# Attention exponentials kept in the score bank and the channel-softmax intermediates moved into the gram bank

A Trainium2 kernel in raw Bass, reviewed for correctness before it was run.

## The reference

~~~python
import numpy as np
import jax
import jax.numpy as jnp
def _softmax(x, axis=-1):
    return jax.nn.softmax(x, axis=axis)
def _gelu(x):
    return jax.nn.gelu(x, approximate=True)
def _silu(x):
    return jax.nn.silu(x)
def _sigmoid(x):
    return jax.nn.sigmoid(x)
def _layernorm(x, axis=-1, eps=1e-5):
    m = jnp.mean(x, axis=axis, keepdims=True)
    v = jnp.var(x, axis=axis, keepdims=True)
    return (x - m) / jnp.sqrt(v + eps)
def _scatter_add(tgt, idx, src, axis=0):
    return tgt.at[idx].add(src)
def _segment_sum(src, seg, n):
    return jax.ops.segment_sum(src, seg, n)
kernel_name = 'mk_conv_seq_d1_conv_nchw256_f40d03'
def setup_inputs(seed: int = 0):
    np.random.seed(seed)
    _w = jnp.asarray
    def _rec_inputs():
        import jax
        import jax.numpy as jnp
        _gk = jax.random.key(seed)
        x = 7.22e-05 + 1 * jax.random.normal(jax.random.fold_in(_gk, 1), (16, 256, 64, 32), jnp.float32)
        return x
    x = _rec_inputs()
    def _L0_conv_setup():
        import jax, jax.numpy as jnp
        import numpy as np
        B, C, H, W = (16, 256, 64, 32)
        HID = C // 8
        NEG = -9000000000000000.0
        def _spatial_adj(h, w):
            ii, jj = np.meshgrid(np.arange(h), np.arange(w), indexing='ij')
            pi, pj = (ii.reshape(-1), jj.reshape(-1))
            di = np.abs(pi[:, None] - pi[None, :])
            dj = np.abs(pj[:, None] - pj[None, :])
            return (di <= 1) & (dj <= 1) & ~((di == 0) & (dj == 0))
        def _channel_adj(c):
            i = np.arange(c)
            return np.abs(i[:, None] - i[None, :]) == 1
        def _bn_relu(y, g, b, m, v):
            inv = g / jnp.sqrt(v + 1e-05)
            return jax.nn.relu(y * inv[:, None, None] + (b - m * inv)[:, None, None])
        key = jax.random.key(seed)
        ks = jax.random.split(key, 12)
        return {'x': jax.random.normal(ks[0], (B, C, H, W), dtype=jnp.float32), 'wa': jax.random.normal(ks[1], (HID, C), dtype=jnp.float32) * 0.05, 'ga': jax.random.uniform(ks[2], (HID,), dtype=jnp.float32) + 0.5, 'ba': jax.random.normal(ks[3], (HID,), dtype=jnp.float32) * 0.1, 'ma': jnp.zeros((HID,), dtype=jnp.float32), 'va': jnp.ones((HID,), dtype=jnp.float32), 'ws': jax.random.normal(ks[4], (HID, C), dtype=jnp.float32) * 0.05, 'gs': jax.random.uniform(ks[5], (HID,), dtype=jnp.float32) + 0.5, 'bs': jax.random.normal(ks[6], (HID,), dtype=jnp.float32) * 0.1, 'ms': jnp.zeros((HID,), dtype=jnp.float32), 'vs': jnp.ones((HID,), dtype=jnp.float32), 'gama': jax.random.uniform(ks[7], (1,), dtype=jnp.float32)}
    _L0_conv_all = _L0_conv_setup()
    _L0_conv_in = {k: v for k, v in _L0_conv_all.items() if k in ('wa', 'ga', 'ba', 'ma', 'va', 'ws', 'gs', 'bs', 'ms', 'vs', 'gama', )}
    del _L0_conv_all
    return {
        "x": x,
        "L0_conv_wa": _L0_conv_in["wa"],
        "L0_conv_ga": _L0_conv_in["ga"],
        "L0_conv_ba": _L0_conv_in["ba"],
        "L0_conv_ma": _L0_conv_in["ma"],
        "L0_conv_va": _L0_conv_in["va"],
        "L0_conv_ws": _L0_conv_in["ws"],
        "L0_conv_gs": _L0_conv_in["gs"],
        "L0_conv_bs": _L0_conv_in["bs"],
        "L0_conv_ms": _L0_conv_in["ms"],
        "L0_conv_vs": _L0_conv_in["vs"],
        "L0_conv_gama": _L0_conv_in["gama"],
    }
def reference(x, L0_conv_wa, L0_conv_ga, L0_conv_ba, L0_conv_ma, L0_conv_va, L0_conv_ws, L0_conv_gs, L0_conv_bs, L0_conv_ms, L0_conv_vs, L0_conv_gama):
    import jax
    import jax.numpy as jnp
    def _L0_conv_ref(x, wa, ga, ba, ma, va, ws, gs, bs, ms, vs, gama):
        import jax, jax.numpy as jnp
        import numpy as np
        B, C, H, W = (16, 256, 64, 32)
        HID = C // 8
        NEG = -9000000000000000.0
        def _spatial_adj(h, w):
            ii, jj = np.meshgrid(np.arange(h), np.arange(w), indexing='ij')
            pi, pj = (ii.reshape(-1), jj.reshape(-1))
            di = np.abs(pi[:, None] - pi[None, :])
            dj = np.abs(pj[:, None] - pj[None, :])
            return (di <= 1) & (dj <= 1) & ~((di == 0) & (dj == 0))
        def _channel_adj(c):
            i = np.arange(c)
            return np.abs(i[:, None] - i[None, :]) == 1
        def _bn_relu(y, g, b, m, v):
            inv = g / jnp.sqrt(v + 1e-05)
            return jax.nn.relu(y * inv[:, None, None] + (b - m * inv)[:, None, None])
        b, c, h, w = x.shape
        n = h * w
        adj = jnp.asarray(_spatial_adj(h, w))
        cadj = jnp.asarray(_channel_adj(c))
        alpha = _bn_relu(jnp.einsum('bchw,oc->bohw', x, wa), ga, ba, ma, va)
        sigma = _bn_relu(jnp.einsum('bchw,oc->bohw', x, ws), gs, bs, ms, vs)
        xf = x.reshape(b, c, n)
        af = alpha.reshape(b, -1, n)
        sf = sigma.reshape(b, -1, n)
        att = jnp.einsum('bkn,bkm->bnm', af, sf)
        att = jax.nn.softmax(jnp.where(adj, att, NEG), axis=2)
        h_s = jnp.einsum('bnm,bcm->bcn', att, xf).reshape(b, c, h, w)
        Gc = jnp.einsum('bcn,bdn->bcd', xf, xf)
        catt = jax.nn.softmax(jnp.where(cadj, Gc, NEG), axis=2)
        h_p = jnp.einsum('bcd,bdn->bcn', catt, xf).reshape(b, c, h, w)
        h_prime = jax.nn.elu(h_s + h_p)
        return (1.0 - gama) * x + gama * h_prime
    def _gn(v, G=32, eps=1e-5):
        B_, C_, H_, W_ = v.shape
        g = v.reshape(B_, G, C_ // G, H_, W_)
        m = jnp.mean(g, axis=(2, 3, 4), keepdims=True)
        s = jnp.var(g, axis=(2, 3, 4), keepdims=True)
        return ((g - m) / jnp.sqrt(s + eps)).reshape(v.shape)
    def _ln_c(v, eps=1e-6):
        m = jnp.mean(v, axis=1, keepdims=True)
        s = jnp.var(v, axis=1, keepdims=True)
        return (v - m) / jnp.sqrt(s + eps)
    def _ln_t(v, eps=1e-5):
        m = jnp.mean(v, axis=-1, keepdims=True)
        s = jnp.var(v, axis=-1, keepdims=True)
        return (v - m) / jnp.sqrt(s + eps)
    def _to_tokens(v):
        B_, C_, H_, W_ = v.shape
        return v.reshape(B_, C_, H_ * W_).transpose(0, 2, 1)
    def _from_tokens(t, like):
        B_, C_, H_, W_ = like.shape
        return t.transpose(0, 2, 1).reshape(B_, C_, H_, W_)
    x = _L0_conv_ref(x, L0_conv_wa, L0_conv_ga, L0_conv_ba, L0_conv_ma, L0_conv_va, L0_conv_ws, L0_conv_gs, L0_conv_bs, L0_conv_ms, L0_conv_vs, L0_conv_gama)
    return x
_drawn_inputs = setup_inputs
def setup_inputs(seed=0):
    import zlib
    import numpy as np
    out = dict(_drawn_inputs(seed))
    spreads = {'L0_conv_ma': (0.0, 0.1),
     'L0_conv_va': (1.0, 0.6),
     'L0_conv_ms': (0.0, 0.3),
     'L0_conv_vs': (1.0, 0.594)}
    factors = {}
    for name, (base, spread) in spreads.items():
        noise = np.random.default_rng([zlib.crc32(name.encode()), seed]).standard_normal(out[name].shape)
        drawn = base * np.exp(spread * noise) if base else spread * noise
        out[name] = jnp.asarray(drawn.astype(out[name].dtype))
    for name, factor in factors.items():
        out[name] = (out[name] * factor).astype(out[name].dtype)
    return out
~~~

## The kernel before

This version passed the check below.

~~~python
from contextlib import ExitStack
import concourse.bass as bass
from concourse import mybir
B, C, H, W = 16, 256, 64, 32
HID = C // 8
P = 128
HALF = C // P
N = H * W
QUARTERS = P // HID
QR = H // QUARTERS
QN = QR * W
WIN = 4 * W
KEYS = WIN // 2
GROUPS = N // WIN
GQ = GROUPS // QUARTERS
STEPS = B * QUARTERS
XBUFS = 3
BLENDS = 4
NEG = -9000000000000000.0
BAND = HID + 1
SHIFT = 64
EDGE, HALO = 128, 384
SPREAD = 112
NEARS = 4 * 16
C_ID, C_DOWN = 0, P
C_BAND = 2 * P
C_END = C_BAND + 3 * BAND
C_MASK = C_END + 4
MASKS = 6 * WIN
C_ALL = C_MASK + MASKS
V_GAMA = 8
def graph_attention(nc, x, w_t, vectors, constants, out):
    fp32, bf16 = mybir.dt.float32, mybir.dt.bfloat16
    ALU = mybir.AluOpType
    ACT = mybir.ActivationFunctionType
    AX = mybir.AxisListType
    x_img = x.rearrange("b (p h) r w -> b p h (r w)", h=HALF)
    out_img = out.rearrange("b (p h) r w -> b p h (r w)", h=HALF)
    ctx = ExitStack()
    with ctx:
        def sb(name, shape, dt=fp32):
            return ctx.enter_context(nc.sbuf_tensor(name, shape, dt))
        def bank(name):
            return ctx.enter_context(nc.psum_tensor(name, [P, 512], fp32))
        def sem(name):
            return ctx.enter_context(nc.semaphore(name))
        xs = [sb(f"x{j}", [P, HALF, N + 2 * W]) for j in range(XBUFS)]
        near = [sb(f"near{j}", [P, HALF, N]) for j in range(2)]
        upper = [sb(f"upper{j}", [P, GROUPS + 1, C]) for j in range(2)]
        const = sb("const", [P, C_ALL])
        ident_b = sb("ident_b", [P, P], bf16)
        mask_b = sb("mask_b", [P, MASKS], bf16)
        wt = sb("wt", [P, HALF, 2 * HID])
        vec = sb("vec", [P, 9])
        bn = sb("bn", [P, 8, 2])
        mix = sb("mix", [P, 2])
        query = [sb(f"query{j}", [P, QN]) for j in range(2)]
        key = [sb(f"key{j}", [P, QN + 2 * W]) for j in range(2)]
        neg_max = [sb(f"neg_max{i}", [P, GQ]) for i in range(2)]
        row_sum = [sb(f"row_sum{i}", [P, GQ]) for i in range(2)]
        row_inv = [sb(f"row_inv{i}", [P, GQ]) for i in range(2)]
        probs = [sb(f"probs{i}", [P, GQ, WIN]) for i in range(2)]
        probs_t = [sb(f"probs_t{i}", [P, GQ * P]) for i in range(2)]
        band = sb("band", [P, 3, BAND])
        gram = sb("gram", [P, 3])
        gram_e = sb("gram_e", [P, 2, 2])
        pair_max = sb("pair_max", [P, 2])
        gram_d = sb("gram_d", [P, 2, 2])
        gram_x = sb("gram_x", [P, 2, 2])
        pair_sum = sb("pair_sum", [P, 2])
        pair_inv = sb("pair_inv", [P, 2])
        catt = sb("catt", [P, 2, 2])
        elu = [sb(f"elu{i}", [P, HALF, QN]) for i in range(2)]
        blend = [sb(f"blend{i}", [P, HALF, QN]) for i in range(BLENDS)]
        xp = bank("xp")
        score = bank("score")
        et = bank("et")
        gb = bank("gb")
        z = [[bank(f"z{i}{h}") for h in range(HALF)] for i in range(2)]
        const_in = sem("const_in")
        ident_in = sem("ident_in")
        x_in = [[sem(f"x_in{j}{q}") for q in range(QUARTERS)] for j in range(XBUFS)]
        near_in = [[sem(f"near_in{j}{q}") for q in range(QUARTERS)] for j in range(2)]
        stored = [sem(f"stored{i}") for i in range(BLENDS)]
        pads_done = sem("pads_done")
        near_zero = sem("near_zero")
        casts_done = sem("casts_done")
        bn_step = sem("bn_step")
        bn_var = sem("bn_var")
        bn_root = sem("bn_root")
        bn_done = sem("bn_done")
        z_open = sem("z_open")
        xt_done = sem("xt_done")
        xt_out = sem("xt_out")
        query_done = sem("query_done")
        query_out = sem("query_out")
        key_done = sem("key_done")
        key_out = sem("key_out")
        halo_done = sem("halo_done")
        halo_out = sem("halo_out")
        score_done = sem("score_done")
        max_done = sem("max_done")
        exp_done = sem("exp_done")
        inv_done = sem("inv_done")
        norm_done = sem("norm_done")
        pt_done = sem("pt_done")
        pt_out = sem("pt_out")
        gram_done = sem("gram_done")
        gram_step = sem("gram_step")
        gram_side = sem("gram_side")
        shift_done = sem("shift_done")
        gram_ready = sem("gram_ready")
        gram_exp = sem("gram_exp")
        catt_done = sem("catt_done")
        product_done = sem("product_done")
        mix_done = sem("mix_done")
        z_half = sem("z_half")
        z_done = sem("z_done")
        ez_done = sem("ez_done")
        elu_done = sem("elu_done")
        gama_done = sem("gama_done")
        keep_done = sem("keep_done")
        blend_done = sem("blend_done")
        block = ctx.enter_context(nc.Block())
        ident = const[:, C_ID:C_ID + P]
        slots = range(-QUARTERS, STEPS + 3)
        def real(s):
            return 0 <= s < STEPS
        def cols(q):
            return slice(W + q * QN, W + (q + 1) * QN)
        @block.sync
        def _(sp):
            def load_x(b, q):
                if b >= XBUFS:
                    s = (b - XBUFS) * QUARTERS + q
                    sp.wait_ge(halo_done, b - XBUFS + 1)
                    sp.wait_ge(product_done, 2 * s + 2)
                    sp.wait_ge(keep_done, s + 1)
                    sp.wait_ge(near_in[(b - XBUFS) % 2][q], NEARS * ((b - XBUFS) // 2 + 1))
                sp.dma_start(xs[b % XBUFS][:, :, cols(q)], x_img[b][:, :, q * QN:(q + 1) * QN])\
                    .then_inc(x_in[b % XBUFS][q], 16)
            def build_near(b, q):
                sp.wait_ge(x_in[b % XBUFS][q], 16 * (b // XBUFS + 1))
                if b >= 2:
                    sp.wait_ge(mix_done, 2 * ((b - 2) * QUARTERS + q) + 2)
                j, signal = b % 2, near_in[b % 2][q]
                xb = xs[b % XBUFS]
                for lo, hi in ((0, SPREAD), (SPREAD, P - 1)):
                    sp.dma_start(near[j][lo + 1:hi + 1, 0, q * QN:(q + 1) * QN], xb[lo:hi, 1, cols(q)]).then_inc(signal, 16)
                    sp.dma_start(near[j][lo:hi, 1, q * QN:(q + 1) * QN], xb[lo + 1:hi + 1, 0, cols(q)]).then_inc(signal, 16)
            def store(s):
                sp.wait_ge(blend_done, s + 1)
                q = s % QUARTERS
                sp.dma_start(out_img[s // QUARTERS, :, :, q * QN:(q + 1) * QN], blend[s % BLENDS][:, :, :])\
                    .then_inc(stored[s % BLENDS], 16)
            sp.dma_start(const[:, 0:C_BAND], constants[:, 0:C_BAND]).then_inc(ident_in, 16)
            load_x(0, 0)
            sp.dma_start(vec[:, :], vectors).then_inc(const_in, 16)
            sp.dma_start(wt[:, :, :], w_t).then_inc(const_in, 16)
            for q in range(1, QUARTERS):
                load_x(0, q)
            sp.dma_start(const[:, C_BAND:], constants[:, C_BAND:]).then_inc(const_in, 16)
            sp.wait_ge(near_zero, 2)
            for t in slots:
                b, q = t // QUARTERS, t % QUARTERS
                if b + 2 < B:
                    load_x(b + 2, q)
                if b + 1 < B:
                    build_near(b + 1, q)
                if real(t - 3):
                    store(t - 3)
            for i in range(BLENDS):
                sp.wait_ge(stored[i], 16 * (STEPS // BLENDS))
        @block.gpsimd
        def _(pool):
            def keep_x(s):
                b, q = s // QUARTERS, s % QUARTERS
                if s == 0:
                    pool.wait_ge(bn_var, 1)
                pool.wait_ge(x_in[b % XBUFS][q], 16 * (b // XBUFS + 1))
                if s >= BLENDS:
                    pool.wait_ge(stored[s % BLENDS], 16 * (s // BLENDS))
                nc.gpsimd.tensor_scalar(blend[s % BLENDS][:, :, :], xs[b % XBUFS][:, :, cols(q)], mix[:, 0:1], mix[:, 1:2],
                                        ALU.mult, ALU.add).then_inc(keep_done, 1)
            def add_elu(s):
                pool.wait_ge(keep_done, s + 1)
                pool.wait_ge(gama_done, s + 1)
                nc.gpsimd.tensor_tensor(blend[s % BLENDS][:, :, :], elu[s % 2][:, :, :], blend[s % BLENDS][:, :, :],
                                        ALU.add).then_inc(blend_done, 1)
            for j in range(XBUFS):
                nc.gpsimd.memset(xs[j][:, :, 0:W], 0.0).then_inc(pads_done, 1)
                nc.gpsimd.memset(xs[j][:, :, W + N:], 0.0).then_inc(pads_done, 1)
            for j in range(2):
                nc.gpsimd.memset(near[j][:, :, :], 0.0).then_inc(near_zero, 1)
            for t in slots:
                if real(t - 1):
                    keep_x(t - 1)
                if real(t - 3):
                    add_elu(t - 3)
        @block.scalar
        def _(act):
            def move_xt(b, q, i):
                g = GQ * q + 2 * i
                act.wait_ge(xt_done, 2 * QUARTERS * b + 2 * q + i + 1)
                if b >= 2:
                    act.wait_ge(z_done, (b - 2) * QUARTERS + q + 1)
                nc.scalar.activation(upper[b % 2][:, g:g + 2, :], xp[:, :].rearrange("p (v c) -> p v c", v=2),
                                     ACT.Copy).then_inc(xt_out, 1)
            def move_query(b):
                act.wait_ge(query_done, b + 1)
                nc.scalar.activation(query[b % 2][:, :], gb[:, :], ACT.Relu, bias=bn[:, 7, 0:1], scale=bn[:, 6, 0:1])\
                    .then_inc(query_out, 1)
            def move_key(b):
                act.wait_ge(key_done, b + 1)
                nc.scalar.activation(key[b % 2][:, W:W + QN], gb[:, :], ACT.Relu, bias=bn[:, 7, 1:2],
                                     scale=bn[:, 6, 1:2]).then_inc(key_out, 1)
            def move_halo(b):
                act.wait_ge(halo_done, b + 1)
                nc.scalar.activation(key[b % 2][:, :].rearrange("p (r w) -> p r w", w=W)[:, 0:QR + 2:QR + 1, :],
                                     gb[:, HALO:HALO + 2 * W].rearrange("p (r w) -> p r w", w=W), ACT.Relu,
                                     bias=bn[:, 7, 1:2], scale=bn[:, 6, 1:2]).then_inc(halo_out, 1)
                if b >= 2:
                    act.wait_ge(z_done, (b - 1) * QUARTERS)
                nc.scalar.activation(upper[b % 2][0:KEYS, GROUPS, :], gb[0:KEYS, EDGE:EDGE + C], ACT.Copy)\
                    .then_inc(halo_out, 1)
            def exp_scores(s):
                act.wait_ge(max_done, s + 1)
                if s >= 2:
                    act.wait_ge(pt_done, s - 1)
                for v in range(GQ):
                    last = nc.scalar.activation(probs[s % 2][:, v, :], score[:, v * WIN:(v + 1) * WIN], ACT.Exp,
                                                bias=neg_max[s % 2][:, v:v + 1], accum_out=row_sum[s % 2][:, v:v + 1])
                last.then_inc(exp_done, 1)
            def exp_gram(b):
                act.wait_ge(gram_ready, b + 1)
                nc.scalar.activation(gram_x[:, :, :], gram_d[:, :, :], ACT.Exp).then_inc(gram_exp, 1)
            def weigh_own(s, h):
                b, q = s // QUARTERS, s % QUARTERS
                act.wait_ge(catt_done, b + 1)
                if s < 2:
                    act.wait_ge(z_open, 1)
                if s >= 2:
                    act.wait_ge(elu_done, 2 * (s - 2) + h + 1)
                nc.scalar.activation(z[s % 2][h][:, :], xs[b % XBUFS][:, 1 - h, cols(q)], ACT.Identity,
                                     scale=catt[:, h, 1 - h:2 - h], bias=1.0).then_inc(product_done, 1)
            def exp_z(s, h):
                act.wait_ge(z_done, s + 1)
                if s >= 2:
                    act.wait_ge(blend_done, s - 1)
                nc.scalar.activation(elu[s % 2][:, h, :], z[s % 2][h][:, :], ACT.Exp, bias=-1.0)\
                    .then_inc(ez_done, 1)
            def times_gama(s):
                act.wait_ge(elu_done, 2 * s + 2)
                nc.scalar.activation(elu[s % 2][:, :, :], elu[s % 2][:, :, :], ACT.Identity,
                                     scale=vec[:, V_GAMA:V_GAMA + 1]).then_inc(gama_done, 1)
            act.wait_ge(bn_var, 1)
            nc.scalar.activation(bn[:, 1, :], bn[:, 0, :], ACT.Sqrt).then_inc(bn_root, 1)
            act.wait_ge(bn_done, 1)
            for t in slots:
                b, q = t // QUARTERS, t % QUARTERS
                for h in range(HALF):
                    if real(t - 3):
                        exp_z(t - 3, h)
                if b + 1 < B:
                    move_xt(b + 1, q, 0)
                if q == 2 and b + 1 < B:
                    move_query(b + 1)
                if q == 3 and b + 1 < B:
                    move_key(b + 1)
                if real(t - 3):
                    times_gama(t - 3)
                if q == 1 and 0 <= b < B:
                    exp_gram(b)
                if real(t):
                    exp_scores(t)
                if b + 1 < B:
                    move_xt(b + 1, q, 1)
                if q == 3 and b + 1 < B:
                    move_halo(b + 1)
                for h in range(HALF):
                    if real(t - 1):
                        weigh_own(t - 1, h)
        @block.vector
        def _(dve):
            steps = [0]
            def chain(ins):
                steps[0] += 1
                ins.then_inc(bn_step, 1)
                dve.wait_ge(bn_step, steps[0])
            gram_steps = [0]
            def then(ins):
                gram_steps[0] += 1
                ins.then_inc(gram_step, 1)
                dve.wait_ge(gram_step, gram_steps[0])
            def maxima(s):
                dve.wait_ge(score_done, s + 1)
                nc.vector.reduce_max(neg_max[s % 2][:, :], score[:, :].rearrange("p (v m) -> p v m", m=WIN), AX.X,
                                     negate=True).then_inc(max_done, 1)
            def normalise(s):
                dve.wait_ge(exp_done, s + 1)
                nc.vector.reciprocal(row_inv[s % 2][:, :], row_sum[s % 2][:, :]).then_inc(inv_done, 1)
                dve.wait_ge(inv_done, s + 1)
                nc.vector.tensor_tensor(probs[s % 2][:, :, :], probs[s % 2][:, :, :],
                                        row_inv[s % 2][:, :].unsqueeze(2).to_broadcast([P, GQ, WIN]),
                                        ALU.mult).then_inc(norm_done, 1)
            def move_probs(s):
                dve.wait_ge(pt_done, s + 1)
                if s >= 2:
                    dve.wait_ge(z_done, s - 1)
                nc.vector.tensor_copy(probs_t[s % 2][:, :], et[:, :]).then_inc(pt_out, 1)
            def mix_channels(s, h):
                b, q = s // QUARTERS, s % QUARTERS
                dve.wait_ge(near_in[b % 2][q], NEARS * (b // 2 + 1))
                dve.wait_ge(product_done, 2 * s + h + 1)
                zh = z[s % 2][h]
                nc.vector.scalar_tensor_tensor(zh[:, :], near[b % 2][:, h, q * QN:(q + 1) * QN], catt[:, h, h:h + 1],
                                               zh[:, :], ALU.mult, ALU.add).then_inc(mix_done, 1)
            def elu_out(s, h):
                dve.wait_ge(ez_done, 2 * s + h + 1)
                nc.vector.scalar_tensor_tensor(elu[s % 2][:, h, :], elu[s % 2][:, h, :], 1.0, z[s % 2][h][:, :],
                                               ALU.min, ALU.max).then_inc(elu_done, 1)
            def gram_pick(b):
                dve.wait_ge(gram_done, b + 1)
                then(nc.vector.tensor_tensor(band[:, :, :], const[:, C_BAND:C_BAND + 3 * BAND]
                                             .rearrange("p (l k) -> p l k", l=3),
                                             gb[:, 0:BAND].unsqueeze(1).to_broadcast([P, 3, BAND]),
                                             ALU.mult))
                nc.vector.reduce_sum(gram[:, :], band[:, :, :], AX.X).then_inc(gram_side, 1)
            def gram_softmax_in(b):
                dve.wait_ge(gram_side, b + 1)
                flat = gram_e[:, :, :].rearrange("p s l -> p (s l)")
                nc.vector.tensor_tensor(flat[:, 0:3], gram[:, :], const[:, C_END:C_END + 3], ALU.add)
                dve.wait_ge(shift_done, b + 1)
                then(nc.vector.tensor_tensor(flat[:, 3:4], gb[:, SHIFT:SHIFT + 1], const[:, C_END + 3:C_END + 4],
                                             ALU.add))
                then(nc.vector.reduce_max(pair_max[:, :], gram_e[:, :, :], AX.X))
                nc.vector.tensor_tensor(gram_d[:, :, :], gram_e[:, :, :],
                                        pair_max[:, :].unsqueeze(2).to_broadcast([P, 2, 2]),
                                        ALU.subtract).then_inc(gram_ready, 1)
            def gram_softmax_out(b):
                dve.wait_ge(gram_exp, b + 1)
                then(nc.vector.reduce_sum(pair_sum[:, :], gram_x[:, :, :], AX.X))
                then(nc.vector.reciprocal(pair_inv[:, :], pair_sum[:, :]))
                nc.vector.tensor_tensor(catt[:, :, :], gram_x[:, :, :],
                                        pair_inv[:, :].unsqueeze(2).to_broadcast([P, 2, 2]),
                                        ALU.mult).then_inc(catt_done, 1)
            dve.wait_ge(ident_in, 16)
            nc.vector.tensor_copy(ident_b[:, :], ident).then_inc(casts_done, 1)
            dve.wait_ge(const_in, 48)
            nc.vector.tensor_copy(mask_b[:, :], const[:, C_MASK:C_MASK + MASKS]).then_inc(casts_done, 1)
            part = vec[:, 0:8].rearrange("p (s n) -> p n s", s=2)
            chain(nc.vector.tensor_scalar(bn[:, 0, :], part[:, 3, :], 1e-5, None, ALU.add))
            nc.vector.tensor_scalar(mix[:, 0:1], vec[:, 8:9], -1.0, 1.0, ALU.mult, ALU.add)
            nc.vector.tensor_scalar(mix[:, 1:2], vec[:, 8:9], -1.0, None, ALU.mult).then_inc(bn_var, 1)
            dve.wait_ge(bn_root, 1)
            chain(nc.vector.reciprocal(bn[:, 2, :], bn[:, 1, :]))
            chain(nc.vector.tensor_tensor(bn[:, 3, :], bn[:, 0, :], bn[:, 2, :], ALU.mult))
            chain(nc.vector.tensor_tensor(bn[:, 4, :], bn[:, 1, :], bn[:, 3, :], ALU.add))
            chain(nc.vector.tensor_scalar(bn[:, 3, :], bn[:, 4, :], 0.5, None, ALU.mult))
            chain(nc.vector.reciprocal(bn[:, 5, :], bn[:, 3, :]))
            chain(nc.vector.tensor_tensor(bn[:, 6, :], part[:, 0, :], bn[:, 5, :], ALU.mult))
            chain(nc.vector.tensor_tensor(bn[:, 2, :], part[:, 2, :], bn[:, 6, :], ALU.mult))
            nc.vector.tensor_tensor(bn[:, 7, :], part[:, 1, :], bn[:, 2, :], ALU.subtract).then_inc(bn_done, 1)
            for t in slots:
                b, q = t // QUARTERS, t % QUARTERS
                for h in range(HALF):
                    if real(t - 3):
                        elu_out(t - 3, h)
                if q == 1 and 0 <= b < B:
                    gram_softmax_in(b)
                if real(t):
                    maxima(t)
                if real(t - 1):
                    move_probs(t - 1)
                if q == 1 and 0 <= b < B:
                    gram_softmax_out(b)
                if q == 0 and 0 <= b < B:
                    gram_pick(b)
                if real(t):
                    normalise(t)
                for h in range(HALF):
                    if real(t - 1):
                        mix_channels(t - 1, h)
        @block.tensor
        def _(pe):
            def mm(o, l, r, start, stop, **kw):
                return nc.tensor.matmul(o, l, r, start=start, stop=stop, skip_group_check=True, **kw)
            def transpose_x(b, q, i):
                xb = xs[b % XBUFS]
                pe.wait_ge(x_in[b % XBUFS][q], 16 * (b // XBUFS + 1))
                if b + q + i > 0:
                    pe.wait_ge(xt_out, 2 * QUARTERS * b + 2 * q + i)
                for v in range(2):
                    at0 = (GQ * q + 2 * i + v) * WIN
                    for h in range(HALF):
                        last = nc.tensor.transpose(xp[:, v * C + h * P:v * C + (h + 1) * P], xb[:, h, at0:at0 + WIN], ident)
                last.then_inc(xt_done, 1)
            def project(b, weights, signal):
                xb = xs[b % XBUFS]
                for h in range(HALF):
                    for q in range(QUARTERS):
                        last = mm(gb[q * HID:(q + 1) * HID, :], wt[:, h, weights], xb[:, h, cols(q)],
                                  h == 0, h == HALF - 1, tile_position=(0, q * HID))
                last.then_inc(signal, 1)
            def project_query(b):
                pe.wait_ge(x_in[b % XBUFS][QUARTERS - 1], 16 * (b // XBUFS + 1))
                if b > 0:
                    pe.wait_ge(gram_ready, b)
                project(b, slice(0, HID), query_done)
            def project_key(b):
                pe.wait_ge(query_out, b + 1)
                project(b, slice(HID, 2 * HID), key_done)
            def edges(b):
                xb = xs[b % XBUFS]
                pe.wait_ge(key_out, b + 1)
                for h in range(HALF):
                    nc.tensor.transpose(gb[0:KEYS, EDGE + h * P:EDGE + (h + 1) * P],
                                        xb[:, h, GROUPS * WIN:GROUPS * WIN + KEYS], ident)
                for h in range(HALF):
                    rows = xb[:, h, :].rearrange("p (r w) -> p r w", w=W)
                    for q in range(QUARTERS):
                        last = mm(gb[q * HID:(q + 1) * HID, HALO:HALO + 2 * W], wt[:, h, HID:],
                                  rows[:, q * QR:q * QR + QR + 2:QR + 1, :],
                                  h == 0, h == HALF - 1, tile_position=(0, q * HID))
                last.then_inc(halo_done, 1)
            def gram_band(b):
                pe.wait_ge(xt_out, 2 * QUARTERS * (b + 1))
                pe.wait_ge(halo_out, 2 * (b + 1))
                for g in range(GROUPS + 1):
                    k = P if g < GROUPS else KEYS
                    for blk in range(P // HID):
                        mine, other = blk * HID, P + blk * HID - 1
                        last = mm(gb[mine:mine + HID, 0:BAND], upper[b % 2][0:k, g, mine:mine + HID],
                                  upper[b % 2][0:k, g, other:other + BAND], g == 0, g == GROUPS, tile_position=(0, mine))
                last.then_inc(gram_done, 1)
            def shift_gram(b):
                pe.wait_ge(gram_side, b + 1)
                mm(gb[:, SHIFT:SHIFT + 1], const[:, C_DOWN:C_DOWN + P], gram[:, 0:1], True, True)\
                    .then_inc(shift_done, 1)
            def scores(s):
                b, q = s // QUARTERS, s % QUARTERS
                pe.wait_ge(halo_out, 2 * (b + 1))
                if s > 0:
                    pe.wait_ge(exp_done, s)
                m0 = (q > 0) * WIN + (q == QUARTERS - 1) * WIN
                mm(score[:, :], ident_b[:, :], mask_b[:, m0:m0 + GQ * WIN], True, False)
                rows = slice(q * HID, (q + 1) * HID)
                for v in range(GQ):
                    k0 = v * WIN
                    own = query[b % 2][rows, k0:k0 + KEYS]
                    low = query[b % 2][rows, k0 + KEYS:k0 + WIN]
                    mm(score[0:64, k0:k0 + WIN], own, key[b % 2][rows, k0:k0 + WIN],
                       False, True, tile_position=(q * HID, 0))
                    mm(score[64:P, k0:k0 + KEYS], low, key[b % 2][rows, k0 + WIN:k0 + WIN + KEYS],
                       False, True, tile_position=(q * HID, 64))
                    last = mm(score[64:P, k0 + KEYS:k0 + WIN], low, key[b % 2][rows, k0 + KEYS:k0 + WIN],
                              False, True, tile_position=(q * HID, 64))
                last.then_inc(score_done, 1)
            def transpose_probs(s):
                pe.wait_ge(norm_done, s + 1)
                if s > 0:
                    pe.wait_ge(pt_out, s)
                for v in range(GQ):
                    last = nc.tensor.transpose(et[:, v * P:(v + 1) * P], probs[s % 2][:, v, :], ident)
                last.then_inc(pt_done, 1)
            def z_sums(s, phase):
                b, q = s // QUARTERS, s % QUARTERS
                if phase == 0:
                    pe.wait_ge(pt_out, s + 1)
                    pe.wait_ge(mix_done, 2 * s + 2)
                else:
                    pe.wait_ge(z_half, s + 1)
                up, pt = upper[b % 2], probs_t[s % 2]
                def add(row, h, g, lo, hi):
                    return mm(z[s % 2][h][:, lo:hi], up[row:row + KEYS, GQ * q + g, h * P:(h + 1) * P],
                              pt[row:row + KEYS, lo:hi], False, True, tile_position=(row, 0))
                even, odd = phase, 1 - phase
                add(0, even, 0, 0, KEYS)
                for g in range(GQ):
                    add(64, odd, g, g * WIN, (g + 1) * WIN)
                    last = add(0, even, g + 1, g * WIN + KEYS, min((g + 1) * WIN + KEYS, QN))
                last.then_inc(z_done if phase else z_half, 1)
            pe.wait_ge(ident_in, 16)
            pe.wait_ge(pads_done, 2 * XBUFS)
            for t in slots:
                b, q = t // QUARTERS, t % QUARTERS
                if b + 1 < B:
                    transpose_x(b + 1, q, 0)
                if t == 0:
                    pe.wait_ge(casts_done, 2)
                    for i in range(2):
                        for h in range(HALF):
                            last = mm(z[i][h][:, :], ident_b[:, :], mask_b[:, 0:QN], True, True)
                    last.then_inc(z_open, 1)
                if q == 0 and real(t - 2):
                    z_sums(t - 2, 0)
                if real(t):
                    scores(t)
                if q == 0 and 0 <= b < B:
                    gram_band(b)
                if q > 0 and real(t - 2):
                    z_sums(t - 2, 0)
                if b + 1 < B:
                    transpose_x(b + 1, q, 1)
                if real(t - 1):
                    transpose_probs(t - 1)
                if q == 1 and b + 1 < B:
                    if b < 0:
                        pe.wait_ge(const_in, 48)
                    project_query(b + 1)
                if q == 2 and b + 1 < B:
                    project_key(b + 1)
                if q == 3 and b + 1 < B:
                    edges(b + 1)
                if real(t - 2):
                    z_sums(t - 2, 1)
                if q == 0 and 0 <= b < B:
                    shift_gram(b)
def shape_constants():
    import numpy as np
    const = np.zeros((P, C_ALL), np.float32)
    i = np.arange(P)
    const[i, C_ID + i] = 1.0
    const[i[1:], C_DOWN + i[:-1]] = 1.0
    const[i, C_BAND + i % HID] = 1.0
    const[0, C_BAND] = 0.0
    for n in range(1, 3):
        const[i, C_BAND + n * BAND + i % HID + 1] = 1.0
    const[0, C_END] = NEG
    const[P - 1, C_END + 3] = NEG
    kind, query_row, query_col = i // KEYS, (i // W) % 2 + 1, i % W
    key_row, key_col = np.arange(WIN) // W, np.arange(WIN) % W
    key_row = (key_row + 2 * kind[:, None]) % 4
    di = abs(query_row[:, None] - key_row)
    dj = abs(query_col[:, None] - key_col)
    near = (di <= 1) & (dj <= 1) & ~((di == 0) & (dj == 0))
    for n in range(6):
        inside = np.ones((P, WIN), bool)
        if n == 0:
            inside &= ~((kind[:, None] == 0) & (key_row == 0))
        if n == 5:
            inside &= ~((kind[:, None] == 1) & (key_row == 3))
        const[:, C_MASK + n * WIN:C_MASK + (n + 1) * WIN] = np.where(near & inside, 0.0, NEG)
    return const
def kernel(**inputs):
    import numpy as np
    import concourse.bacc as bacc
    from concourse.bass_utils import run_bass_kernel_spmd
    a = {name.replace("L0_conv_", ""): np.asarray(v) for name, v in inputs.items()}
    w_t = np.concatenate([a["wa"], a["ws"]], axis=0).T.reshape(P, HALF, 2 * HID)
    norms = np.stack([a[n + s] for s in "as" for n in "gbmv"], axis=1)
    vectors = np.concatenate([np.tile(norms, (QUARTERS, 1)), np.tile(a["gama"].reshape(1, 1), (P, 1))], axis=1)
    arrays = {"x_dram": a["x"], "w_dram": w_t, "vectors_dram": vectors, "constants_dram": shape_constants()}
    arrays = {name: np.ascontiguousarray(v) for name, v in arrays.items()}
    nc = bacc.Bacc("TRN2", target_bir_lowering=False, num_devices=1)
    args = [nc.dram_tensor(name, v.shape, mybir.dt.from_np(v.dtype), kind="ExternalInput").ap()
            for name, v in arrays.items()]
    out = nc.dram_tensor("out_dram", (B, C, H, W), mybir.dt.float32, kind="ExternalOutput").ap()
    graph_attention(nc, *args, out)
    result = run_bass_kernel_spmd(nc, [arrays], core_ids=[0])
    return result.results[0]["out_dram"]
~~~

## The change

The change keeps softmax intermediates in PSUM. The spatial exponentials overwrite the score bank in place, and `normalise` reads them from there and writes `probs`. The channel softmax places its band sums, logits and exponentials in spare columns of `gb` (`SIDES`, `PAIRS`, `POWERS`), leaving, of the band sums, only the one column that feeds the shift matmul in SBUF. Waits are retargeted so that each bank is released after its new last reader, and the next query projection moves to the end of its slot.

~~~diff
--- before.py
+++ after.py
@@ -18,8 +18,9 @@
 BLENDS = 4
 NEG = -9000000000000000.0
 BAND = HID + 1
 SHIFT = 64
+SIDES, PAIRS, POWERS = 68, 72, 76
 EDGE, HALO = 128, 384
 SPREAD = 112
 NEARS = 4 * 16
 C_ID, C_DOWN = 0, P
@@ -61,13 +62,11 @@
         row_inv = [sb(f"row_inv{i}", [P, GQ]) for i in range(2)]
         probs = [sb(f"probs{i}", [P, GQ, WIN]) for i in range(2)]
         probs_t = [sb(f"probs_t{i}", [P, GQ * P]) for i in range(2)]
         band = sb("band", [P, 3, BAND])
-        gram = sb("gram", [P, 3])
-        gram_e = sb("gram_e", [P, 2, 2])
+        gram = sb("gram", [P, 1])
         pair_max = sb("pair_max", [P, 2])
         gram_d = sb("gram_d", [P, 2, 2])
-        gram_x = sb("gram_x", [P, 2, 2])
         pair_sum = sb("pair_sum", [P, 2])
         pair_inv = sb("pair_inv", [P, 2])
         catt = sb("catt", [P, 2, 2])
         elu = [sb(f"elu{i}", [P, HALF, QN]) for i in range(2)]
@@ -75,8 +74,10 @@
         xp = bank("xp")
         score = bank("score")
         et = bank("et")
         gb = bank("gb")
+        pairs = gb[:, PAIRS:PAIRS + 4].rearrange("p (s l) -> p s l", l=2)
+        powers = gb[:, POWERS:POWERS + 4].rearrange("p (s l) -> p s l", l=2)
         z = [[bank(f"z{i}{h}") for h in range(HALF)] for i in range(2)]
         const_in = sem("const_in")
         ident_in = sem("ident_in")
         x_in = [[sem(f"x_in{j}{q}") for q in range(QUARTERS)] for j in range(XBUFS)]
@@ -224,17 +225,15 @@
                 nc.scalar.activation(upper[b % 2][0:KEYS, GROUPS, :], gb[0:KEYS, EDGE:EDGE + C], ACT.Copy)\
                     .then_inc(halo_out, 1)
             def exp_scores(s):
                 act.wait_ge(max_done, s + 1)
-                if s >= 2:
-                    act.wait_ge(pt_done, s - 1)
                 for v in range(GQ):
-                    last = nc.scalar.activation(probs[s % 2][:, v, :], score[:, v * WIN:(v + 1) * WIN], ACT.Exp,
+                    last = nc.scalar.activation(score[:, v * WIN:(v + 1) * WIN], score[:, v * WIN:(v + 1) * WIN], ACT.Exp,
                                                 bias=neg_max[s % 2][:, v:v + 1], accum_out=row_sum[s % 2][:, v:v + 1])
                 last.then_inc(exp_done, 1)
             def exp_gram(b):
                 act.wait_ge(gram_ready, b + 1)
-                nc.scalar.activation(gram_x[:, :, :], gram_d[:, :, :], ACT.Exp).then_inc(gram_exp, 1)
+                nc.scalar.activation(powers, gram_d[:, :, :], ACT.Exp).then_inc(gram_exp, 1)
             def weigh_own(s, h):
                 b, q = s // QUARTERS, s % QUARTERS
                 act.wait_ge(catt_done, b + 1)
                 if s < 2:
@@ -299,9 +298,11 @@
             def normalise(s):
                 dve.wait_ge(exp_done, s + 1)
                 nc.vector.reciprocal(row_inv[s % 2][:, :], row_sum[s % 2][:, :]).then_inc(inv_done, 1)
                 dve.wait_ge(inv_done, s + 1)
-                nc.vector.tensor_tensor(probs[s % 2][:, :, :], probs[s % 2][:, :, :],
+                if s >= 2:
+                    dve.wait_ge(pt_done, s - 1)
+                nc.vector.tensor_tensor(probs[s % 2][:, :, :], score[:, :].rearrange("p (v m) -> p v m", m=WIN),
                                         row_inv[s % 2][:, :].unsqueeze(2).to_broadcast([P, GQ, WIN]),
                                         ALU.mult).then_inc(norm_done, 1)
             def move_probs(s):
                 dve.wait_ge(pt_done, s + 1)
@@ -324,25 +325,24 @@
                 then(nc.vector.tensor_tensor(band[:, :, :], const[:, C_BAND:C_BAND + 3 * BAND]
                                              .rearrange("p (l k) -> p l k", l=3),
                                              gb[:, 0:BAND].unsqueeze(1).to_broadcast([P, 3, BAND]),
                                              ALU.mult))
-                nc.vector.reduce_sum(gram[:, :], band[:, :, :], AX.X).then_inc(gram_side, 1)
+                then(nc.vector.reduce_sum(gb[:, SIDES:SIDES + 3], band[:, :, :], AX.X))
+                nc.vector.tensor_copy(gram[:, :], gb[:, SIDES:SIDES + 1]).then_inc(gram_side, 1)
             def gram_softmax_in(b):
-                dve.wait_ge(gram_side, b + 1)
-                flat = gram_e[:, :, :].rearrange("p s l -> p (s l)")
-                nc.vector.tensor_tensor(flat[:, 0:3], gram[:, :], const[:, C_END:C_END + 3], ALU.add)
+                nc.vector.tensor_tensor(gb[:, PAIRS:PAIRS + 3], gb[:, SIDES:SIDES + 3], const[:, C_END:C_END + 3], ALU.add)
                 dve.wait_ge(shift_done, b + 1)
-                then(nc.vector.tensor_tensor(flat[:, 3:4], gb[:, SHIFT:SHIFT + 1], const[:, C_END + 3:C_END + 4],
-                                             ALU.add))
-                then(nc.vector.reduce_max(pair_max[:, :], gram_e[:, :, :], AX.X))
-                nc.vector.tensor_tensor(gram_d[:, :, :], gram_e[:, :, :],
+                then(nc.vector.tensor_tensor(gb[:, PAIRS + 3:PAIRS + 4], gb[:, SHIFT:SHIFT + 1],
+                                             const[:, C_END + 3:C_END + 4], ALU.add))
+                then(nc.vector.reduce_max(pair_max[:, :], pairs, AX.X))
+                nc.vector.tensor_tensor(gram_d[:, :, :], pairs,
                                         pair_max[:, :].unsqueeze(2).to_broadcast([P, 2, 2]),
                                         ALU.subtract).then_inc(gram_ready, 1)
             def gram_softmax_out(b):
                 dve.wait_ge(gram_exp, b + 1)
-                then(nc.vector.reduce_sum(pair_sum[:, :], gram_x[:, :, :], AX.X))
+                then(nc.vector.reduce_sum(pair_sum[:, :], powers, AX.X))
                 then(nc.vector.reciprocal(pair_inv[:, :], pair_sum[:, :]))
-                nc.vector.tensor_tensor(catt[:, :, :], gram_x[:, :, :],
+                nc.vector.tensor_tensor(catt[:, :, :], powers,
                                         pair_inv[:, :].unsqueeze(2).to_broadcast([P, 2, 2]),
                                         ALU.mult).then_inc(catt_done, 1)
             dve.wait_ge(ident_in, 16)
             nc.vector.tensor_copy(ident_b[:, :], ident).then_inc(casts_done, 1)
@@ -404,9 +404,9 @@
                 last.then_inc(signal, 1)
             def project_query(b):
                 pe.wait_ge(x_in[b % XBUFS][QUARTERS - 1], 16 * (b // XBUFS + 1))
                 if b > 0:
-                    pe.wait_ge(gram_ready, b)
+                    pe.wait_ge(catt_done, b)
                 project(b, slice(0, HID), query_done)
             def project_key(b):
                 pe.wait_ge(query_out, b + 1)
                 project(b, slice(HID, 2 * HID), key_done)
@@ -440,9 +440,9 @@
             def scores(s):
                 b, q = s // QUARTERS, s % QUARTERS
                 pe.wait_ge(halo_out, 2 * (b + 1))
                 if s > 0:
-                    pe.wait_ge(exp_done, s)
+                    pe.wait_ge(norm_done, s)
                 m0 = (q > 0) * WIN + (q == QUARTERS - 1) * WIN
                 mm(score[:, :], ident_b[:, :], mask_b[:, m0:m0 + GQ * WIN], True, False)
                 rows = slice(q * HID, (q + 1) * HID)
                 for v in range(GQ):
@@ -503,18 +503,18 @@
                 if b + 1 < B:
                     transpose_x(b + 1, q, 1)
                 if real(t - 1):
                     transpose_probs(t - 1)
-                if q == 1 and b + 1 < B:
-                    if b < 0:
-                        pe.wait_ge(const_in, 48)
-                    project_query(b + 1)
                 if q == 2 and b + 1 < B:
                     project_key(b + 1)
                 if q == 3 and b + 1 < B:
                     edges(b + 1)
                 if real(t - 2):
                     z_sums(t - 2, 1)
+                if q == 1 and b + 1 < B:
+                    if b < 0:
+                        pe.wait_ge(const_in, 48)
+                    project_query(b + 1)
                 if q == 0 and 0 <= b < B:
                     shift_gram(b)
 def shape_constants():
     import numpy as np
~~~

## The check

The check is the build for the chip, then a run in the instruction-level simulator with its race detector on. The run must end, and the outputs must be finite and agree with the reference within bounds. The ways it can end:

A. it passes
B. a data race: two accesses to the same memory (SBUF, PSUM or DRAM) that nothing orders, a PSUM bank conflict among them
C. a semaphore race: a wait that different increments can meet, or an increment or clear that is not ordered with a wait and can change what the wait sees
D. deadlock or hang: instructions wait on each other for ever, whether the build finds the cycle, the simulator stops, or the run times out
E. NaN or inf turns up in an output or on the way
F. wrong values: finite, but they differ from the reference by more than the check allows
G. a read of memory that was never written or still holds another tile's data, or an access out of bounds
H. the build refuses the kernel: no space, an operand or instruction that the hardware rules do not allow, or a check of the builder such as low-precision accumulation
I. the chip stops the program with an error

## The review, before the run

**Riskiest: bank `gb` between `gram_pick` and `gram_softmax_in`.**
- VectorE writes `gb[:, 68:71]`, copies column 68 to `gram` and raises `gram_side`. TensorE's `shift_gram(b)` waits for `gram_side >= b + 1` and writes `gb[:, 64:65]` on all 128 partitions with start set.
- VectorE's first instruction in `gram_softmax_in(b)` is now `tensor_tensor(gb[:, PAIRS:PAIRS + 3], gb[:, SIDES:SIDES + 3], ...)`. It reads columns 68 to 70 and writes columns 72 to 74 of the same bank. `dve.wait_ge(shift_done, b + 1)` stands one line below it.
- In the old version this add touched only SBUF (`flat`, `gram`), so its place before the wait was harmless.

Another path could still order the two.
- For b = 0, VectorE runs `gram_pick(0)`, `normalise(0)` and then the add. `mix_channels(-1)` and `elu_out(-2)` are not real. The waits passed are `exp_done` and `inv_done`, and neither follows the shift matmul.
- For b > 0, `elu_out(4b-2)` waits on `ez_done`, which follows `z_done` from `z_sums(4b-2, 1)`. TensorE issues that before `shift_gram(b)`, so it shows nothing about the shift matmul.
- The reverse order is absent too, because `gram_side` fires before the add.

A TensorE write and a VectorE read and write of one bank, in all four quadrants, are therefore unordered. The columns are disjoint, so values would be right if the two do not overlap in time. The Trainium skill's PSUM page says PSUM must be guarded by bank and quadrant rather than by address, and that such an overlap raises a collision. Timing often separates the two, since `normalise` or `elu_out` fills the gap, but no semaphore does.

**Rest of `gb`: safe.**
- The reduction into columns 68 to 70 is waited through `then` before the copy.
- `powers` is written after `gram_ready` and read after `gram_exp`.
- `project_query` overwrites the bank only after `catt_done >= b`, which follows the last read of `powers`.
- `gram_band` waits for both `halo_out` increments.

**Score bank: safe.**
- The order is PE, `score_done`, DVE maxima, `max_done`, ACT in-place exp, `exp_done`, DVE normalise, `norm_done`, next PE write (`pe.wait_ge(norm_done, s)`).
- The mask matmul restarts the whole bank, so leftover exponentials do not matter.

**Reused SBUF buffers: safe.**
- `probs[s % 2]` is rewritten after `pt_done >= s - 1`, now waited on VectorE, the new writer.
- `row_sum[s % 2]` loses ACT's `pt_done` wait. `max_done` for s still comes after VectorE waited for the reciprocal of s-2.
- `neg_max` is covered by the `exp_done` waited in `normalise(s-2)`.
- `gram` is rewritten only after the previous `shift_done`.

**Deadlock: none found.**
- At slot 4b+1, `project_query(b+1)` needs catt of b. VectorE reaches that after `maxima(4b+1)` and `move_probs(4b)`, whose producers `scores(4b+1)` and `transpose_probs(4b)` come earlier on TensorE.
- `move_query` runs in the next slot.
- `scores(t)` needs `normalise(t-1)`, which needs `transpose_probs(t-3)`. Each of these lies in an earlier slot.

**Counts: safe.** `gram_step` gains one increment per batch, and the Python counter in `then` follows it. The other semaphores keep their per-trip increments.

**Operand rules: safe.** Each VectorE instruction has at most one PSUM tensor input, and all PSUM writes are fp32. Columns 64, 68–70, 72–75 and 76–79 do not overlap each other or the band at 0–32.

**Uninitialised reads and numerics: safe.** Every column is written before it is read. A started matmul clears written-bits, not data, so columns 68 to 74 survive the shift. The arithmetic is unchanged.

**Least trusted:** the first add of `gram_softmax_in`, ahead of its `shift_done` wait. The remaining doubt is whether the detector judges PSUM by bank and by ordering, or by address or actual overlap.

Chances: A 25, B 66, C 2, D 2, E 1, F 1, G 1, H 1, I 1.
Forecast: B.

## The result

The version failed with a data race.

~~~text
PsumBankConflict: PSUM bank conflict (core 0): DVE READ(gb) and the earlier PE WRITE(gb) both use PSUM bank 3, partitions 0-31, and nothing orders them: the earlier instruction is PE instruction #152 and engine DVE is only synchronized with PE instructions through #147. Two engines may not access one 2048-byte PSUM bank within the same 32-partition quadrant at the same time, reads included and whether or not their bytes overlap (here partitions 0-127 on PE and 0-127 on DVE): the bank is one single-ported RAM per partition and the hardware does not arbitrate. On trn2 the NEFF runs to completion and NRT reports TRAINIUM_NC_ERROR_TYPE_PSUM_COLLISION (NRT_EXEC_COMPLETED_WITH_ERR, code 1004), a colliding read can return corrupted data and a colliding Activation or DVE write is mostly dropped; measured for every pairing of a PE write, an Activation read or write and a DVE read or write in one block, clean across quadrants and across banks. Order the two with a semaphore wait, or put them on different banks. (neuron-cc's scheduler fences such pairs, in a pass concourse does not run; Tile serializes the accesses to each PSUM bank.)
Prior Instruction I-4760 :  PE Matmult wait:S[gram_side]>=1 out=[dt.float32@gb_set+64:[[512, 128], [1, 1]]] in=[dt.float32@gram_set:[[1, 128], [1, 1]], dt.float32@const_set+128:[[1127, 128], [1, 128]]] start_tensor_calc=True stop_tensor_calc=True tile_size=(128, 128) tile_position=(0, 0)  update:S[shift_done]++1
Current Instruction I-3009 : DVE TensorTensor out=[dt.float32@gb_set+72:[[512, 128], [1, 3]]] in=[dt.float32@gb_set+68:[[512, 128], [1, 3]], dt.float32@const_set+355:[[1127, 128], [1, 3]]] op=AluOpType.add 
  Fi
~~~

## The repair

A later version passed the same check. Against the failing version:

~~~diff
--- before.py
+++ after.py
@@ -329,8 +329,8 @@
                 then(nc.vector.reduce_sum(gb[:, SIDES:SIDES + 3], band[:, :, :], AX.X))
                 nc.vector.tensor_copy(gram[:, :], gb[:, SIDES:SIDES + 1]).then_inc(gram_side, 1)
             def gram_softmax_in(b):
+                dve.wait_ge(shift_done, b + 1)
                 nc.vector.tensor_tensor(gb[:, PAIRS:PAIRS + 3], gb[:, SIDES:SIDES + 3], const[:, C_END:C_END + 3], ALU.add)
-                dve.wait_ge(shift_done, b + 1)
                 then(nc.vector.tensor_tensor(gb[:, PAIRS + 3:PAIRS + 4], gb[:, SHIFT:SHIFT + 1],
                                              const[:, C_END + 3:C_END + 4], ALU.add))
                 then(nc.vector.reduce_max(pair_max[:, :], pairs, AX.X))
~~~

## Why

**The lines.** In the failing version `gram_softmax_in(b)` opens with `nc.vector.tensor_tensor(gb[:, PAIRS:PAIRS + 3], gb[:, SIDES:SIDES + 3], ...)`. Only the next line is `dve.wait_ge(shift_done, b + 1)`. The add reads columns 68–70 and writes columns 72–74 of bank `gb`, while TensorE's `shift_gram(b)` writes column 64 of that bank on all 128 partitions. Before the change the same add used only the SBUF tensors `flat`, `gram` and `const`, so standing ahead of the wait did no harm. Moving its operands into `gb` made its place matter.

**The trip.** The tool's PE instruction carries `wait:S[gram_side]>=1`, so it is the shift matmul of b = 0. Its DVE instruction has `gb_set+72`, `gb_set+68` and `const_set+355`. C_END is 2·128 + 3·33 = 355, so this is the first add of `gram_softmax_in`.

**The arithmetic behind #147 and #152.** Counting TensorE matmuls and transposes in code order:
- Slots −4 to −1 give 32 transposes from `transpose_x`, 8 matmuls from each of the two projections and 10 instructions from `edges`. That is 58.
- Slot 0 adds 4 transposes (62), 4 matmuls opening the `z` banks (66) and 13 in `scores(0)` (79). `gram_band(0)` adds 17·4 = 68, which reaches 147.
- `transpose_x(1, 0, 1)` is 148 to 151, and `shift_gram(0)` is 152.

So #147 is the last matmul of `gram_band(0)`, the one that raises `gram_done`. VectorE learned of it in `gram_pick(0)`. After that VectorE runs `normalise(0)`, which waits on `exp_done` and `inv_done`, and then the add. Neither wait follows #152. In the other direction, `gram_side` is raised before the add, so TensorE does not wait for the add either. The pair is unordered both ways.

For b > 0 the code shows the same gap. In slot 4b + 1, `elu_out(4b − 2)` waits for work that follows `z_sums(4b − 2, 1)`. TensorE issues that sum before `shift_gram(b)` in slot 4b. The run stopped at b = 0, so later trips were not run.

**The repair.** The one moved line puts `dve.wait_ge(shift_done, b + 1)` above the add. The shift matmul itself raises `shift_done`, so the add, and every later VectorE use of `gb` in that function, starts after the PE write completes. This is a cure, because it adds the missing order. It creates no cycle: the add that now stands behind the wait raises no semaphore, and the rest of that function already stood behind it. `gram_side`, for which the shift waits, is raised by VectorE in slot 4b, before it reaches the wait in slot 4b + 1. The repair changes nothing else, so the in-place exponentials, the `norm_done` and `catt_done` waits and the moved `project_query` passed as they stood.

**Not settled.** The message states missing order. It does not say whether the two accesses overlapped in simulated time. The wrong values an overlap would give were not seen.

## On a chip

Yes, if the two instructions meet in time: the Trainium skill's PSUM page says the hardware neither arbitrates nor stalls, a colliding read mostly returns wrong data, a colliding VectorE write is mostly dropped, and the run ends with status 1004. The add both reads and writes `gb`, so the channel-softmax logits could be corrupted. Nothing shown settles whether the timing on a chip would make them overlap.

## The review in hindsight

The review named the failing pair, the bank and the letter. The deciding step was noticing that `dve.wait_ge(shift_done, b + 1)` stands one line below the add, and that the old add "touched only SBUF". It then looked for any other path that could order the two. For b = 0 it listed the waits VectorE had passed and found that "neither follows the shift matmul". The tool's "only synchronized with PE instructions through #147" confirms this, since #147 is the end of `gram_band(0)`.

It also kept disjoint columns from counting as safety, by guarding PSUM by bank and quadrant. Its one open doubt was whether the detector judges by bank and order, or by address or actual overlap. The message rules out address, "reads included and whether or not their bytes overlap", and gives missing order as its ground, "nothing orders them". No step is contradicted by the run, and the parts it called safe were unchanged in the version that passed.

## What to carry to other kernels

When an intermediate moves from SBUF into a PSUM bank that another engine also reads or writes, recheck every instruction that now touches the bank, including those standing before an existing wait. Spare columns give no protection: engines must be ordered by bank and 32-partition quadrant, reads included. For each such instruction, go through the semaphores its engine has waited on and ask whether they cover each other engine's latest access to that bank, read or write. Then ask whether each other engine's next access to the bank waits for this instruction.
